# A change to a kernel

A Trainium2 kernel in Tile for eight cores. Each change is traced through the code before it is run; then its result is given, and at the end why.

## The inputs

From the reference program:

~~~python
kernel_name = 'mk_macaron_d1_jaxref_r8_d34b66'
~~~

The reference program's inputs, by name, type and shape, before any split over the cores:

~~~text
L0_attn_hidden_states: bfloat16 [1, 2048, 512]
L0_attn_Wq: bfloat16 [4096, 512]
L0_attn_Wk: bfloat16 [1024, 512]
L0_attn_Wv: bfloat16 [1024, 512]
L0_attn_Wo: bfloat16 [512, 4096]
L0_attn_Wg: bfloat16 [4096, 512]
L0_attn_Win: bfloat16 [32, 512]
L0_attn_dt_bias: bfloat16 [32]
L0_attn_A_log_bias: bfloat16 [32]
L0_attn_gnorm_w: bfloat16 [128]
L0_ffn_router_weight: bfloat16 [64, 512]
L0_ffn_router_bias: bfloat16 [64]
L0_ffn_expert_bias: bfloat16 [64, 512]
~~~

## The kernel

This version passes the check below.

~~~python
import numpy as np
import ml_dtypes
import concourse.bass as bass
import concourse.tile as tile
from concourse import mybir
BF = mybir.dt.bfloat16
F32 = mybir.dt.float32
ACT = mybir.ActivationFunctionType
ALU = mybir.AluOpType
PSUM = bass.MemoryType.PSUM
DRAM = bass.MemoryType.DRAM
GROUPS = [list(range(8))]
CORES = ("core_a", "core_b", "hbm")
P = 128
HID = 512
L = 2048
NCH = 16
NH = 4
def input_shard_spec():
    return {
        "L0_attn_Wq": (CORES, None),
        "L0_attn_Wk": (CORES, None),
        "L0_attn_Wv": (CORES, None),
        "L0_attn_Wg": (CORES, None),
        "L0_attn_Win": (CORES, None),
        "L0_attn_dt_bias": (CORES,),
        "L0_attn_A_log_bias": (CORES,),
        "L0_attn_Wo": (None, CORES),
    }
def _tables():
    inv = 1.0 / 10000.0 ** (np.arange(0, P, 2, dtype=np.float32) / P)
    ang = np.arange(L, dtype=np.float32)[None, :] * inv.astype(np.float32)[:, None]
    cos = np.concatenate([np.cos(ang), np.cos(ang)], 0)
    sin = np.concatenate([-np.sin(ang), np.sin(ang)], 0)
    idx = np.arange(P)
    b16 = lambda a: np.ascontiguousarray(a.astype(ml_dtypes.bfloat16))
    sel = np.zeros((P, 8, P), np.float32)
    for n in range(8):
        for s in range(8):
            for t in range(16):
                sel[s * 16 + t, n, n * 16 + t] = 1.0
    return dict(
        cs=b16(np.stack([cos, sin], 1)),
        ident=b16(np.eye(P)),
        ident32=np.eye(P, dtype=np.float32),
        ones=b16(np.full((P, P), 1.0 / P)),
        sel=b16(sel),
        tri=(idx[:, None] <= idx[None, :]).astype(np.float32),
        one32=np.ones((P, P), np.float32),
        mask=np.where(idx[None, :] >= idx[:, None], 0.0, -1e30).astype(np.float32),
    )
def kernel(tc: tile.TileContext, ins: dict, outs: list) -> None:
    from contextlib import ExitStack
    nc = tc.nc
    out = outs[0]
    x_d = ins["L0_attn_hidden_states"]
    with ExitStack() as es:
        const = es.enter_context(tc.tile_pool(name="const", bufs=1))
        big = es.enter_context(tc.tile_pool(name="big", bufs=1))
        work = es.enter_context(tc.tile_pool(name="work", bufs=2))
        small = es.enter_context(tc.tile_pool(name="small", bufs=4))
        psum = es.enter_context(tc.tile_pool(name="psum", bufs=1, space=PSUM))
        dram = es.enter_context(tc.tile_pool(name="dram", bufs=1, space=DRAM))
        def pst(tag, bufs, shape=(P, 512), dt=F32):
            return psum.tile(list(shape), dt, name="ps_" + tag, tag=tag, bufs=bufs)
        ET = mybir.EngineType
        es.enter_context(
            tc.manual_schedule(engines={ET.Activation, ET.PE, ET.DVE, ET.Pool})
        )
        nc.scalar.preload_act_table_set("natural_log_exp_and_others")
        pid = nc.sync.partition_id()
        xv = x_d.rearrange("o (a n r t) h -> (o r) a n t h", a=2, n=8, r=8, t=16)
        xb = []
        for a in range(2):
            t = big.tile([P, HID], BF, name=f"xb{a}")
            nc.sync.dma_start(
                out=t[:],
                in_=xv[bass.ds(pid, 1), a].rearrange("o n t h -> (o n) t h"),
            )
            xb.append(t)
        tab = _tables()
        def load_const(name, dt, q):
            arr = tab[name]
            d = nc.inline_tensor(arr, name=f"c_{name}")
            t = const.tile(list(arr.shape), dt, name=name)
            q.dma_start(out=t[:], in_=d[:])
            return t
        def load_in(name, shape, src, q=nc.sync):
            t = const.tile(shape, BF, name=name)
            q.dma_start(out=t[:], in_=src)
            return t
        def load_w(key, rows):
            nt = rows // P
            tag = {"Wq": "ktok", "Wg": "vtok", "Wo": "gate"}.get(key, "raw_" + key)
            t = big.tile([P, nt, HID], BF, name="raw_" + key, tag=tag, bufs=4 if tag == "gate" else 1)
            nc.sync.dma_start(
                out=t[:], in_=ins["L0_attn_" + key].rearrange("(a p) h -> p a h", p=P)
            )
            return t
        ident = load_const("ident", BF, nc.gpsimd)
        rw = load_in("rw", [64, HID], ins["L0_ffn_router_weight"][:, :])
        rb = load_in("rb", [1, 64], ins["L0_ffn_router_bias"][:].unsqueeze(0))
        eb = load_in("eb", [64, HID], ins["L0_ffn_expert_bias"][:, :])
        wv = load_w("Wv", 128)
        win = load_in("raw_Win", [NH, HID], ins["L0_attn_Win"][:, :])
        wk = load_w("Wk", 128)
        wq = load_w("Wq", 512)
        wg = load_w("Wg", 512)
        gw = load_in("gw", [P, 1], ins["L0_attn_gnorm_w"][:].unsqueeze(1))
        alog = load_in("alog", [P, NH], ins["L0_attn_A_log_bias"][:].partition_broadcast(P))
        dtb = load_in("dtb", [P, NH], ins["L0_attn_dt_bias"][:].partition_broadcast(P))
        wo = load_w("Wo", 512)
        tri = load_const("tri", F32, nc.gpsimd)
        one32 = load_const("one32", F32, nc.gpsimd)
        ident32 = load_const("ident32", F32, nc.gpsimd)
        ones = load_const("ones", BF, nc.gpsimd)
        mask = load_const("mask", F32, nc.gpsimd)
        cs_t = load_const("cs", BF, nc.sync)
        sel = load_const("sel", BF, nc.sync)
        onesrow = const.tile([1, P], BF, name="onesrow")
        nc.vector.memset(onesrow[:], 1.0)
        eps = const.tile([P, 1], F32, name="eps")
        nc.vector.memset(eps[:], 1e-5)
        sl = lambda i: slice(i * P, (i + 1) * P)
        rot = [0]
        def alt(shape=(P, 512), dt=F32):
            tags = [("y", 2), ("s", 1), ("c", 1), ("ss", 1), ("y", 2), ("o", 1)]
            t = tags[rot[0] % 6]
            rot[0] += 1
            return pst(t[0], t[1], shape, dt)
        rwT = const.tile([P, 4, 64], BF, name="rwT")
        pt = alt((P, 4, 64), BF)
        for kt in range(4):
            nc.tensor.transpose(pt[:, kt, :], rw[:, sl(kt)], ident[:64, :64])
        nc.scalar.copy(rwT[:], pt[:])
        def ln_stats(src, nm, n=P):
            st = small.tile([P, 6], F32, name="st", tag="st")
            nc.vector.bn_stats(st[:n], src)
            mv = small.tile([P, 2], F32, name="mv", tag="mv")
            nc.vector.bn_aggr(mv[:n], st[:n])
            rs = small.tile([P, 1], F32, name="rs", tag="rs")
            nc.scalar.activation(rs[:n], mv[:n, 1:2], ACT.Ln, bias=eps[:n])
            nc.scalar.activation(rs[:n], rs[:n], ACT.Exp, scale=-0.5)
            return mv, rs
        def normed_T(src, mv, rs, dst, n=P):
            h = work.tile([P, HID], BF, name="h", tag="h")
            nc.vector.tensor_scalar(
                h[:n], src, mv[:n, 0:1], rs[:n], op0=ALU.subtract, op1=ALU.mult
            )
            p = pst("proj", 2, (P, 4, P), BF)
            for kt in range(4):
                nc.tensor.transpose(p[:, kt, :n], h[:n, sl(kt)], ident[:n, :n])
            nc.vector.tensor_copy(dst, p[:, :, :n])
        def ffn_steps(src, dst, n=P):
            mv, rs = ln_stats(src, "f", n)
            yield
            hT = work.tile([P, 4, P], BF, name="hT", tag="hT")
            normed_T(src, mv, rs, hT[:, :, :n], n)
            yield
            pl = pst("proj", 2, (P, 64))
            for kt in range(4):
                nc.tensor.matmul(
                    pl[:n], hT[:, kt, :n], rwT[:, kt, :], start=kt == 0, stop=False
                )
            nc.tensor.matmul(pl[:n], onesrow[:, :n], rb[:], start=False, stop=True)
            m8 = small.tile([P, 8], F32, name="m8", tag="m8")
            nc.vector.max(m8[:n], pl[:n])
            nm = small.tile([P, 1], F32, name="nm", tag="nm")
            nc.vector.tensor_scalar(nm[:n], m8[:n, 0:1], -1.0, None, op0=ALU.mult)
            ex = small.tile([P, 64], F32, name="ex", tag="ex", bufs=2)
            z = small.tile([P, 1], F32, name="z", tag="z")
            nc.scalar.activation(ex[:n], pl[:n], ACT.Exp, bias=nm[:n], accum_out=z[:n])
            yield
            w = small.tile([P, 64], BF, name="w", tag="w")
            ws = small.tile([P, 1], F32, name="ws", tag="ws")
            nc.vector.scalar_tensor_tensor(
                w[:n], pl[:n], m8[:n, 7:8], ex[:n], op0=ALU.is_ge, op1=ALU.mult,
                accum_out=ws[:n],
            )
            s2 = small.tile([P, 1], F32, name="s2", tag="s2")
            nc.vector.tensor_scalar(z[:n], z[:n], 2.0, None, op0=ALU.mult)
            nc.vector.reciprocal(s2[:n], z[:n])
            pw = pst("proj", 2, (64, P), BF)
            nc.tensor.transpose(pw[:, :n], w[:n], ident[:n, :n])
            wT = small.tile([64, P], BF, name="wT", tag="wT")
            nc.vector.tensor_copy(wT[:, :n], pw[:, :n])
            u = small.tile([P, 1], F32, name="u", tag="u")
            nc.vector.scalar_tensor_tensor(
                u[:n], ws[:n], s2[:n], rs[:n], op0=ALU.mult, op1=ALU.mult
            )
            c = small.tile([P, 1], F32, name="c", tag="c")
            nc.vector.tensor_scalar(
                c[:n], mv[:n, 0:1], u[:n], -1.0, op0=ALU.mult, op1=ALU.mult
            )
            nc.vector.tensor_scalar(u[:n], u[:n], 1.0, None, op0=ALU.add)
            t = work.tile([P, HID], F32, name="t", tag="fft", bufs=1)
            nc.vector.tensor_scalar(t[:n], src, u[:n], c[:n], op0=ALU.mult, op1=ALU.add)
            yield
            pm = pst("proj", 2)
            nc.tensor.matmul(pm[:n], wT[:, :n], eb[:], start=True, stop=True)
            nc.vector.scalar_tensor_tensor(
                dst, pm[:n], s2[:n], t[:n], op0=ALU.mult, op1=ALU.add
            )
        def exchange(cc, k, dst, src, pattern, repeat):
            kw = dict(repeat=pattern) if repeat else dict(rearrange=pattern)
            inc = cc.remote_dma_broadcast_einops(dst, src, remote_sem=cc.sems[k], **kw)
            cc.wait_inc(cc.sems[k], inc, acquire=[dst])
        evs = [big.tile([P, 8, 4, P], BF, name=f"ev{a}", tag=f"ev{a}") for a in range(2)]
        every = [big.tile([P, 4, 8, P], BF, name=f"hc{a}", tag=f"hc{a}") for a in range(2)]
        x1 = [big.tile([P, HID], F32, name=f"x1_{a}") for a in range(2)]
        x1c = big.tile([32, HID], F32, name="x1c")
        cc1 = es.enter_context(ExitStack())
        ccg = cc1.enter_context(
            tc.collective(replica_groups=GROUPS, shared_outs=[e[:] for e in evs], sems=2)
        )
        def pre(a):
            t = x1[a]
            yield from ffn_steps(xb[a][:], t[:])
            mv, rs = ln_stats(t[:], "n")
            yield
            hn = work.tile([P, 4, P], BF, name="hn", tag="hn")
            normed_T(t[:], mv, rs, hn[:])
            exchange(ccg, a, evs[a][:], hn[:], "R p k f -> S p R k f", True)
            yield
        def wT4(dst, srcs, scale=None):
            p = alt((P, 4, P), BF)
            for i, s in enumerate(srcs):
                nc.tensor.transpose(p[:, i, :], s, ident[:])
            if scale is None:
                nc.scalar.copy(dst, p[:])
            else:
                nc.scalar.activation(dst, p[:], ACT.Copy, scale=scale)
        wvT = const.tile([P, 4, 132], BF, name="wvT")
        wkT = const.tile([P, 4, P], BF, name="wkT")
        wgT = const.tile([P, NH, 4, P], BF, name="wgT")
        wqT = const.tile([P, NH, 4, P], BF, name="wqT")
        woT = const.tile([P, NH, HID], BF, name="woT")
        gw32 = const.tile([P, 1], F32, name="gw32")
        nA = const.tile([P, NH], F32, name="nA")
        def w_v():
            wT4(wvT[:, :, 0:P], [wv[:, 0, sl(k)] for k in range(4)])
            pw_ = alt((P, 4, NH), BF)
            for kt in range(4):
                nc.tensor.transpose(pw_[:, kt, :], win[:, sl(kt)], ident[:NH, :NH])
            nc.scalar.copy(wvT[:, :, P : P + NH], pw_[:])
        def w_k():
            wT4(wkT[:], [wk[:, 0, sl(k)] for k in range(4)])
        def w_g(h):
            wT4(wgT[:, h], [wg[:, h, sl(k)] for k in range(4)])
        def w_q(h):
            wT4(wqT[:, h], [wq[:, h, sl(k)] for k in range(4)])
        def w_o(h):
            wT4(
                woT[:, h, :].rearrange("p (a b) -> p a b", a=4),
                [wo[:, k, sl(h)] for k in range(4)],
                gw32[:],
            )
        A = pre(0)
        next(A)
        next(A)
        next(A)
        w_v()
        w_k()
        w_q(0)
        next(A)
        w_q(1)
        w_q(2)
        next(A)
        B = pre(1)
        w_q(3)
        w_g(0)
        next(A)
        next(B)
        w_g(1)
        w_g(2)
        next(B)
        w_g(3)
        nc.vector.tensor_copy(gw32[:], gw[:])
        nc.scalar.activation(nA[:], alog[:], ACT.Exp)
        nc.vector.tensor_scalar(nA[:], nA[:], -1.0, None, op0=ALU.mult)
        next(B)
        next(B)
        next(B)
        def hcopy(a):
            for kt in range(4):
                nc.vector.tensor_copy(
                    every[a][:, kt].rearrange("p n (r t) -> p n r t", r=8),
                    evs[a][:, :, kt, :].rearrange("p r (n t) -> p n r t", n=8),
                )
        recv = [big.tile([P, 8, HID], BF, name=f"recv{a}") for a in range(2)]
        gate, qT, qe, vw, dec = {}, {}, {}, {}, {}
        ktok = big.tile([P, NCH, P], BF, name="ktok", tag="ktok")
        vtok = big.tile([P, NCH, P], BF, name="vtok", tag="vtok")
        bcol = big.tile([P, NCH, NH], F32, name="bcol")
        cdec = big.tile([P, NCH, NH], F32, name="cdec")
        wcol = big.tile([P, NCH, NH], F32, name="wcol")
        def grp(g, kt):
            n0 = (g % 2) * 64
            return evs[g // 2][:, :, kt, n0 : n0 + 64].rearrange(
                "p r (n t) -> p n r t", n=4
            )
        def v_dt(half):
            ev = every[half]
            zt = small.tile([P, 8, NH], F32, name="zt", tag="zt", bufs=2)
            for n2 in range(4):
                p = alt((P, 2, 256))
                for j in range(2):
                    n = n2 * 2 + j
                    for kt in range(4):
                        nc.tensor.matmul(
                            p[:, j, 0:132],
                            ev[:, kt, n, :],
                            wvT[:, kt, :],
                            start=kt == 0,
                            stop=kt == 3,
                        )
                c0 = half * 8 + n2 * 2
                nc.scalar.copy(vtok[:, c0 : c0 + 2, :], p[:, :, 0:P])
                nc.vector.tensor_tensor(
                    zt[:, n2 * 2 : n2 * 2 + 2, :],
                    p[:, :, P : P + NH],
                    dtb[:].unsqueeze(1).broadcast_to([P, 2, NH]),
                    op=ALU.add,
                )
            s32 = lambda nm: small.tile([P, 8, NH], F32, name=nm, tag=nm, bufs=2)
            yield
            na = s32("na")
            nc.vector.scalar_tensor_tensor(
                na[:], zt[:], -1.0, zt[:], op0=ALU.mult, op1=ALU.min
            )
            nc.scalar.activation(na[:], na[:], ACT.Exp)
            nc.scalar.activation(na[:], na[:], ACT.Ln, bias=1.0)
            dt = s32("dt")
            nc.vector.scalar_tensor_tensor(
                dt[:], zt[:], 0.0, na[:], op0=ALU.max, op1=ALU.add
            )
            g = s32("g")
            nc.vector.tensor_tensor(
                g[:], dt[:], nA[:].unsqueeze(1).broadcast_to([P, 8, NH]), op=ALU.mult
            )
            nc.vector.tensor_scalar(dt[:], dt[:], 1e-18, None, op0=ALU.max)
            yield
            pg = alt((P, 2, 32))
            gf = g[:].rearrange("p a b -> p (a b)")
            nc.tensor.matmul(pg[:, 0, :], tri[:], gf, start=True, stop=True)
            nc.tensor.matmul(pg[:, 1, :], one32[:], gf, start=True, stop=True)
            hs = slice(half * 8, half * 8 + 8)
            nc.scalar.activation(dt[:], dt[:], ACT.Ln)
            nc.scalar.activation(
                cdec[:, hs, :].rearrange("p a b -> p (a b)"), pg[:, 1, :], ACT.Exp
            )
            Gc = s32("Gc")
            Gf = Gc[:].rearrange("p a b -> p (a b)")
            nc.vector.tensor_copy(Gf, pg[:, 0, :])
            nc.vector.tensor_tensor(bcol[:, hs, :], dt[:], Gc[:], op=ALU.subtract)
            wl = s32("wl")
            nc.vector.tensor_tensor(
                wl[:].rearrange("p a b -> p (a b)"), pg[:, 1, :],
                bcol[:, hs, :].rearrange("p a b -> p (a b)"), op=ALU.add
            )
            nc.scalar.activation(wcol[:, hs, :], wl[:], ACT.Exp)
            yield
            pr = alt((32, P))
            nc.tensor.transpose(pr[:], Gf, ident32[:])
            grow = small.tile([32, P], F32, name="grow", tag="grow", bufs=1)
            nc.vector.tensor_copy(grow[:], pr[:])
            erow = small.tile([32, P], BF, name="erow", tag="erow", bufs=1)
            nc.scalar.activation(erow[:], pr[:], ACT.Exp)
            gd = dram.tile([32, P], F32, name=f"gd{half}")
            ed = dram.tile([32, P], BF, name=f"ed{half}")
            nc.sync.dma_start(out=gd[:], in_=grow[:])
            nc.sync.dma_start(out=ed[:], in_=erow[:])
            gb[half] = (gd, ed)
        def fetch(pair, which, store):
            if pair >= NCH // 2:
                return
            src = gb[pair // 4][which]
            rs = slice((pair % 4) * 8, (pair % 4) * 8 + 8)
            t = work.tile(
                [P, 8 * P], (F32, BF)[which], name=("Gb", "eGb")[which], tag=("Gb", "eGb")[which]
            )
            nc.sync.dma_start(
                out=t[:], in_=src[rs, :].rearrange("a b -> (a b)").partition_broadcast(P)
            )
            store[pair] = t[:].rearrange("p (n h i) -> p n h i", n=2, h=NH)
        def gate_mm(g, h):
            if g not in gate:
                gate[g] = big.tile([P, NH, 512], BF, name="gate", tag="gate", bufs=4)
            p = alt()
            for kt in range(4):
                nc.tensor.matmul(
                    p[:], wgT[:, h, kt, :], grp(g, kt), start=kt == 0, stop=kt == 3
                )
            return g, h, p
        def gate_act(g, h, p):
            nc.scalar.activation(gate[g][:, h, :], p[:], ACT.Silu)
        def gate_unit(g, h):
            gate_act(*gate_mm(g, h))
        def qk_unit(g, h, early=False):
            if g not in qT:
                qT[g] = big.tile([P, NH + 1, 512], BF, name="qT", tag="qT", bufs=3)
            raw = work.tile([P, 512], BF, name="raw", tag="raw", bufs=4)
            sw = work.tile([P, 512], BF, name="sw", tag="sw", bufs=4)
            p = alt() if early else pst("proj", 2)
            for kt in range(4):
                w = wkT[:, kt, :] if h == 4 else wqT[:, h, kt, :]
                nc.tensor.matmul(p[:], w, grp(g, kt), start=kt == 0, stop=kt == 3)
            nc.scalar.copy(raw[:], p[:])
            nc.sync.dma_start(out=sw[0:64], in_=raw[64:128])
            nc.sync.dma_start(out=sw[64:128], in_=raw[0:64])
            return g, h, raw, sw
        def rope(unit):
            g, h, raw, sw = unit
            gs = slice(g * 512, (g + 1) * 512)
            nc.vector.tensor_tensor(raw[:], raw[:], cs_t[:, 0, gs], op=ALU.mult)
            nc.vector.tensor_tensor(sw[:], sw[:], cs_t[:, 1, gs], op=ALU.mult)
            nc.vector.tensor_tensor(qT[g][:, h, :], raw[:], sw[:], op=ALU.add)
        def k_transpose(g):
            p = pst("proj", 2, (P, 4, P), BF)
            for j in range(4):
                nc.tensor.transpose(p[:, j, :], qT[g][:, NH, sl(j)], ident[:])
            nc.vector.tensor_copy(ktok[:, g * 4 : g * 4 + 4, :], p[:])
        Gbs, eGbs, gms = {}, {}, {}
        gb = [None, None]
        def p_gm(c):
            if c >= NCH:
                return
            gm = work.tile([P, NH, P], F32, name="gm", tag="gm")
            nc.gpsimd.tensor_tensor(
                gm[:],
                Gbs[c // 2][:, c % 2],
                mask[:].unsqueeze(1).broadcast_to([P, NH, P]),
                op=ALU.add,
            )
            gms[c] = gm
            if c % 2 == 1:
                fetch(c // 2 + 2, 0, Gbs)
        def a_dec(c):
            if c >= NCH:
                return
            gm = gms.pop(c)
            dec[c] = big.tile([P, NH, P], BF, name="dec", tag="dec", bufs=5)
            for h in range(NH):
                nc.scalar.activation(
                    dec[c][:, h, :], gm[:, h, :], ACT.Exp, bias=bcol[:, c, h : h + 1]
                )
        def p_vw(c):
            if c >= NCH - 1:
                return
            vw[c] = big.tile([P, NH, P], BF, name="vw", tag="vw", bufs=9)
            nc.gpsimd.tensor_tensor(
                vw[c][:],
                vtok[:, c, :].unsqueeze(1).broadcast_to([P, NH, P]),
                wcol[:, c, :].unsqueeze(2).broadcast_to([P, NH, P]),
                op=ALU.mult,
            )
        def p_qe(c):
            if c >= NCH:
                return
            if c > 0:
                qe[c] = big.tile([P, NH, P], BF, name="qe", tag="qe", bufs=3)
                nc.gpsimd.tensor_tensor(
                    qe[c][:],
                    qT[c // 4][:, 0:NH, sl(c % 4)],
                    eGbs[c // 2][:, c % 2],
                    op=ALU.mult,
                )
            if c % 2 == 1:
                fetch(c // 2 + 2, 1, eGbs)
        state = {}
        def t_scores(c):
            if c >= NCH:
                return
            cs = sl(c % 4)
            qt = qT[c // 4]
            ps = pst("s", 1, (P, NH, P))
            nc.tensor.matmul(ps[:], qt[:, NH, cs], qt[:, 0:NH, cs], start=True, stop=True)
            state["s", c] = ps
        def v_sd(c):
            if c >= NCH:
                return
            sd = work.tile([P, NH, P], BF, name="sd", tag="sd")
            nc.vector.tensor_tensor(sd[:], state.pop(("s", c))[:], dec[c][:], op=ALU.mult)
            state["sd", c] = sd
        def t_y(c):
            py = pst("y", 2, (P, NH, P))
            nc.tensor.matmul(
                py[:], vtok[:, c, :], state.pop(("sd", c))[:], start=True, stop=c == 0
            )
            if c > 0:
                sb = state["S"]
                for h in range(NH):
                    nc.tensor.matmul(
                        py[:, h, :], sb[:, h, :], qe[c][:, h, :], start=False, stop=h == NH - 1
                    )
            state["py", c] = py
        def t_cs(c):
            if c >= NCH - 1:
                return
            pc = pst("c", 1, (P, NH, P))
            nc.tensor.matmul(pc[:], ktok[:, c, :], vw[c][:], start=True, stop=True)
            state["pc"] = pc
        def p_S(c):
            if c >= NCH - 1 or c == 0:
                return
            tmp = work.tile([P, NH, P], F32, name="tmp", tag="tmp", bufs=1)
            nc.gpsimd.tensor_tensor(
                tmp[:],
                state["S"][:],
                cdec[:, c, :].unsqueeze(2).broadcast_to([P, NH, P]),
                op=ALU.mult,
            )
            state["tmp"] = tmp
        def v_S(c):
            if c >= NCH - 1:
                return
            pc = state.pop("pc")
            sb = work.tile([P, NH, P], BF, name="sb", tag="sb")
            if c == 0:
                nc.vector.tensor_copy(sb[:], pc[:])
            else:
                nc.vector.tensor_tensor(sb[:], pc[:], state.pop("tmp")[:], op=ALU.add)
            state["S"] = sb
        def a_sq(c):
            sq = work.tile([P, NH, P], BF, name="sq", tag="sq")
            nc.scalar.activation(sq[:], state["py", c][:], ACT.Square)
            state["sq", c] = sq
        def v_yg(c):
            yg = work.tile([P, NH, P], BF, name="yg", tag="yg")
            nc.vector.tensor_tensor(
                yg[:], state.pop(("py", c))[:], gate[c // 4][:, :, sl(c % 4)], op=ALU.mult
            )
            state["yg", c] = yg
        def t_ss(c):
            pss = pst("ss", 1, (P, NH, P))
            nc.tensor.matmul(
                pss[:], ones[:], state.pop(("sq", c))[:], start=True, stop=True
            )
            state["ss", c] = pss
        def a_rr(c):
            lt = work.tile([P, NH, P], F32, name="lt", tag="lt", bufs=1)
            nc.scalar.activation(lt[:], state.pop(("ss", c))[:], ACT.Ln, bias=eps[:])
            rr = work.tile([P, NH, P], BF, name="rr", tag="rr")
            nc.scalar.activation(rr[:], lt[:], ACT.Exp, scale=-0.5)
            state["rr", c] = rr
        def v_yn(c):
            if c < 0:
                return
            yg = state["yg", c]
            nc.vector.tensor_tensor(yg[:], yg[:], state.pop(("rr", c))[:], op=ALU.mult)
        def t_o(c):
            if c < 0:
                return
            yg = state.pop(("yg", c))
            po = pst("o", 1)
            for h in range(NH):
                nc.tensor.matmul(
                    po[:], yg[:, h, :], woT[:, h, :], start=h == 0, stop=h == NH - 1
                )
            state["po", c] = po
        def a_ob(c):
            if c < 0:
                return
            if c % 2 == 0:
                state["o"] = work.tile([P, 2, HID], BF, name="ob", tag="ob")
            nc.scalar.copy(state["o"][:, c % 2, :], state.pop(("po", c))[:])
        def send(c, lone=False):
            if c < 0 or (c % 2 == 0 and not lone):
                return
            n = c % 8
            lo = n if lone else n - 1
            exchange(
                cc,
                c - 7 if lone else c // 2,
                recv[c // 8][:, lo : n + 1, :],
                state["o"][:, lo % 2 : n % 2 + 1, :],
                "R (S t) c f -> S (R t) c f",
                False,
            )
        ov = out.rearrange("o (a n r t) h -> (o a) n t r h", a=2, n=8, r=8, t=16)
        def finish_steps(a, n0, n1, res, k):
            np_ = (n1 - n0) * 16
            pa = pst("proj", 2)
            for n in range(n0, n1):
                nc.tensor.matmul(
                    pa[:np_],
                    sel[:, n - n0, :np_],
                    recv[a][:, n, :],
                    start=n == n0,
                    stop=n == n1 - 1,
                )
            x2 = work.tile([P, HID], F32, name="x2", tag="x2", bufs=2)
            nc.vector.tensor_tensor(x2[:np_], pa[:np_], res, op=ALU.add)
            yield
            ob = work.tile([P, HID], BF, name="fo", tag="fo", bufs=2)
            yield from ffn_steps(x2[:np_], ob[:np_], np_)
            dst = fin[a][n0 * 16 : n1 * 16]
            exchange(cc, 9 + k, dst, ob[:np_], "R p f -> S p R f", True)
            for n in range(n0, n1):
                nc.sync.dma_start(out=ov[a, n], in_=fin[a][n * 16 : (n + 1) * 16])
            yield
        pend = []
        def step_unit(g, h):
            u = qk_unit(g, h, True)
            if len(pend) > 1:
                rope(pend.pop(0))
            pend.append(u)
        hcopy(0)
        step_unit(0, 4)
        va = v_dt(0)
        next(va)
        list(B)
        step_unit(0, 0)
        next(va)
        step_unit(0, 1)
        next(va)
        step_unit(0, 2)
        list(va)
        fetch(0, 0, Gbs)
        p_gm(0)
        p_gm(1)
        step_unit(0, 3)
        fetch(0, 1, eGbs)
        cc1.close()
        nc.sync.dma_start(out=x1c[:], in_=x1[1][96:128])
        step_unit(1, 4)
        fetch(1, 0, Gbs)
        a_dec(0)
        step_unit(1, 0)
        a_dec(1)
        step_unit(1, 1)
        p_gm(2)
        for c in range(8):
            p_vw(c)
        step_unit(1, 2)
        fetch(1, 1, eGbs)
        a_dec(2)
        hcopy(1)
        step_unit(1, 3)
        vb = v_dt(1)
        next(vb)
        next(vb)
        gates = [(g, h) for g in range(4) for h in range(NH)]
        ng = lambda: gate_unit(*gates.pop(0))
        gq = []
        for _ in range(1):
            gq.append(gate_mm(*gates.pop(0)))
        next(vb)
        gq.append(gate_mm(*gates.pop(0)))
        list(vb)
        gq.append(gate_mm(*gates.pop(0)))
        for u in gq:
            gate_act(*u)
        fin = [
            big.tile([P, 8, HID], BF, name=f"fin{a}", tag=f"hc{a}") for a in range(2)
        ]
        cc = es.enter_context(
            tc.collective(
                replica_groups=GROUPS,
                shared_outs=[t[:] for t in recv + fin],
                sems=12,
            )
        )
        p_gm(3)
        p_qe(0)
        p_qe(1)
        while pend:
            rope(pend.pop(0))
        for _ in range(3):
            ng()
        k_transpose(0)
        for h in range(NH):
            w_o(h)
            ng()
        t_scores(0)
        v_sd(0)
        for _ in range(3):
            ng()
        k_transpose(1)
        while gates:
            ng()
        units = [(g, h) for g in (2, 3) for h in (4, 0, 1, 2, 3)]
        nc.scalar.preload_act_table_set("natural_log_exp_and_others")
        pend = []
        fa = None
        done_k = []
        for c in range(NCH):
            t_y(c)
            t_scores(c + 1)
            t_cs(c)
            v_yn(c - 1)
            t_o(c - 1)
            p_S(c)
            a_sq(c)
            a_dec(c + 3)
            v_sd(c + 1)
            v_S(c)
            t_ss(c)
            a_ob(c - 1)
            send(c - 1)
            a_rr(c)
            v_yg(c)
            for u in pend:
                rope(u)
                if u[1] == 4:
                    done_k.append(u[0])
            pend = []
            if c < 10:
                pend.append(qk_unit(*units.pop(0)))
            if done_k and c % 4 == 2:
                k_transpose(done_k.pop(0))
            p_qe(c + 2)
            p_vw(c + 8)
            p_gm(c + 4)
            if c == 10:
                fa = finish_steps(0, 0, 8, x1[0][:], 0)
            if c >= 10:
                next(fa, None)
        list(fa)
        fb = finish_steps(1, 0, 6, x1[1][0:96], 1)
        fc = finish_steps(1, 6, 8, x1c[:], 2)
        c = NCH
        send(c - 2, True)
        v_yn(c - 1)
        next(fb)
        t_o(c - 1)
        a_ob(c - 1)
        send(c - 1, True)
        next(fb)
        next(fb)
        next(fb)
        next(fc)
        next(fb)
        next(fc)
        next(fb)
        list(fc)
        list(fb)
~~~

## The check

Each version is built for the chip and then run in the instruction-level simulator with its race detector on. The run must end, and the outputs must be finite and agree with the reference within bounds. A version can fail by a data race, a semaphore race, a deadlock, NaN or inf, wrong values, a read of memory that it has not written, or a refusal by the build. The simulator fills memory that was never written with NaN and refuses most reads of bytes that still belong to an earlier tile. Tile gives a tile its slot at its first write; tiles of one tag take their slots in the order in which the code first writes them, while other ready work may be reordered; a deadlock over slots is found when the kernel is built.

## Change 1, to the kernel above

~~~diff
--- before.py
+++ after.py
@@ -104,8 +104,8 @@
         wv = load_w("Wv", 128)
         win = load_in("raw_Win", [NH, HID], ins["L0_attn_Win"][:, :])
         wk = load_w("Wk", 128)
+        wg = load_w("Wg", 512)
         wq = load_w("Wq", 512)
-        wg = load_w("Wg", 512)
         gw = load_in("gw", [P, 1], ins["L0_attn_gnorm_w"][:].unsqueeze(1))
         alog = load_in("alog", [P, NH], ins["L0_attn_A_log_bias"][:].partition_broadcast(P))
         dtb = load_in("dtb", [P, NH], ins["L0_attn_dt_bias"][:].partition_broadcast(P))
@@ -150,7 +150,7 @@
             p = pst("proj", 2, (P, 4, P), BF)
             for kt in range(4):
                 nc.tensor.transpose(p[:, kt, :n], h[:n, sl(kt)], ident[:n, :n])
-            nc.vector.tensor_copy(dst, p[:, :, :n])
+            (nc.scalar.copy if n == P else nc.vector.tensor_copy)(dst, p[:, :, :n])
         def ffn_steps(src, dst, n=P):
             mv, rs = ln_stats(src, "f", n)
             yield
@@ -255,32 +255,29 @@
                 [wo[:, k, sl(h)] for k in range(4)],
                 gw32[:],
             )
-        A = pre(0)
-        next(A)
-        next(A)
-        next(A)
-        w_v()
-        w_k()
-        w_q(0)
-        next(A)
-        w_q(1)
-        w_q(2)
-        next(A)
-        B = pre(1)
-        w_q(3)
-        w_g(0)
-        next(A)
-        next(B)
-        w_g(1)
-        w_g(2)
-        next(B)
-        w_g(3)
+        A, B = pre(0), pre(1)
+        for fill in (
+            [],
+            [w_v, w_k],
+            [lambda: w_g(0), lambda: w_g(1)],
+            [lambda: w_g(2), lambda: w_g(3)],
+            [lambda: w_q(0), lambda: w_q(1)],
+        ):
+            next(A)
+            next(B)
+            for f in fill:
+                f()
+        list(A)
+        list(B)
+        nc.sync.dma_start(out=x1c[:], in_=x1[1][96:128])
         nc.vector.tensor_copy(gw32[:], gw[:])
         nc.scalar.activation(nA[:], alog[:], ACT.Exp)
         nc.vector.tensor_scalar(nA[:], nA[:], -1.0, None, op0=ALU.mult)
-        next(B)
-        next(B)
-        next(B)
+        for h in (2, 3):
+            w_q(h)
+        for h in range(NH):
+            w_o(h)
+        cc1.close()
         def hcopy(a):
             for kt in range(4):
                 nc.vector.tensor_copy(
@@ -299,31 +296,30 @@
             return evs[g // 2][:, :, kt, n0 : n0 + 64].rearrange(
                 "p r (n t) -> p n r t", n=4
             )
-        def v_dt(half):
-            ev = every[half]
-            zt = small.tile([P, 8, NH], F32, name="zt", tag="zt", bufs=2)
-            for n2 in range(4):
-                p = alt((P, 2, 256))
-                for j in range(2):
-                    n = n2 * 2 + j
-                    for kt in range(4):
-                        nc.tensor.matmul(
-                            p[:, j, 0:132],
-                            ev[:, kt, n, :],
-                            wvT[:, kt, :],
-                            start=kt == 0,
-                            stop=kt == 3,
-                        )
-                c0 = half * 8 + n2 * 2
-                nc.scalar.copy(vtok[:, c0 : c0 + 2, :], p[:, :, 0:P])
-                nc.vector.tensor_tensor(
-                    zt[:, n2 * 2 : n2 * 2 + 2, :],
-                    p[:, :, P : P + NH],
-                    dtb[:].unsqueeze(1).broadcast_to([P, 2, NH]),
-                    op=ALU.add,
-                )
-            s32 = lambda nm: small.tile([P, 8, NH], F32, name=nm, tag=nm, bufs=2)
-            yield
+        zt = small.tile([P, NCH, NH], F32, name="zt", tag="zt", bufs=1)
+        def v_dt(n2):
+            p = alt((P, 2, 256))
+            c0 = n2 * 2
+            for j in range(2):
+                for kt in range(4):
+                    nc.tensor.matmul(
+                        p[:, j, 0:132],
+                        every[c0 // 8][:, kt, c0 % 8 + j, :],
+                        wvT[:, kt, :],
+                        start=kt == 0,
+                        stop=kt == 3,
+                    )
+            nc.scalar.copy(vtok[:, c0 : c0 + 2, :], p[:, :, 0:P])
+            nc.vector.tensor_tensor(
+                zt[:, c0 : c0 + 2, :],
+                p[:, :, P : P + NH],
+                dtb[:].unsqueeze(1).broadcast_to([P, 2, NH]),
+                op=ALU.add,
+            )
+        def dt_chain():
+            W = NCH * NH
+            s32 = lambda nm: small.tile([P, NCH, NH], F32, name=nm, tag=nm, bufs=1)
+            fl = lambda t: t[:].rearrange("p a b -> p (a b)")
             na = s32("na")
             nc.vector.scalar_tensor_tensor(
                 na[:], zt[:], -1.0, zt[:], op0=ALU.mult, op1=ALU.min
@@ -336,46 +332,37 @@
             )
             g = s32("g")
             nc.vector.tensor_tensor(
-                g[:], dt[:], nA[:].unsqueeze(1).broadcast_to([P, 8, NH]), op=ALU.mult
+                g[:], dt[:], nA[:].unsqueeze(1).broadcast_to([P, NCH, NH]), op=ALU.mult
             )
             nc.vector.tensor_scalar(dt[:], dt[:], 1e-18, None, op0=ALU.max)
             yield
-            pg = alt((P, 2, 32))
-            gf = g[:].rearrange("p a b -> p (a b)")
-            nc.tensor.matmul(pg[:, 0, :], tri[:], gf, start=True, stop=True)
-            nc.tensor.matmul(pg[:, 1, :], one32[:], gf, start=True, stop=True)
-            hs = slice(half * 8, half * 8 + 8)
+            pg = alt((P, 2, W))
+            nc.tensor.matmul(pg[:, 0, :], tri[:], fl(g), start=True, stop=True)
+            Gc = s32("Gc")
+            nc.vector.tensor_copy(fl(Gc), pg[:, 0, :])
+            nc.tensor.matmul(pg[:, 1, :], one32[:], fl(g), start=True, stop=True)
             nc.scalar.activation(dt[:], dt[:], ACT.Ln)
-            nc.scalar.activation(
-                cdec[:, hs, :].rearrange("p a b -> p (a b)"), pg[:, 1, :], ACT.Exp
-            )
-            Gc = s32("Gc")
-            Gf = Gc[:].rearrange("p a b -> p (a b)")
-            nc.vector.tensor_copy(Gf, pg[:, 0, :])
-            nc.vector.tensor_tensor(bcol[:, hs, :], dt[:], Gc[:], op=ALU.subtract)
-            wl = s32("wl")
-            nc.vector.tensor_tensor(
-                wl[:].rearrange("p a b -> p (a b)"), pg[:, 1, :],
-                bcol[:, hs, :].rearrange("p a b -> p (a b)"), op=ALU.add
-            )
-            nc.scalar.activation(wcol[:, hs, :], wl[:], ACT.Exp)
-            yield
-            pr = alt((32, P))
-            nc.tensor.transpose(pr[:], Gf, ident32[:])
-            grow = small.tile([32, P], F32, name="grow", tag="grow", bufs=1)
+            nc.scalar.activation(fl(cdec), pg[:, 1, :], ACT.Exp)
+            yield
+            pr = alt((W, P))
+            nc.tensor.transpose(pr[:], fl(Gc), ident32[:])
+            grow = small.tile([W, P], F32, name="grow", tag="grow", bufs=1)
             nc.vector.tensor_copy(grow[:], pr[:])
-            erow = small.tile([32, P], BF, name="erow", tag="erow", bufs=1)
+            erow = small.tile([W, P], BF, name="erow", tag="erow", bufs=1)
             nc.scalar.activation(erow[:], pr[:], ACT.Exp)
-            gd = dram.tile([32, P], F32, name=f"gd{half}")
-            ed = dram.tile([32, P], BF, name=f"ed{half}")
             nc.sync.dma_start(out=gd[:], in_=grow[:])
             nc.sync.dma_start(out=ed[:], in_=erow[:])
-            gb[half] = (gd, ed)
+            nc.vector.tensor_tensor(bcol[:], dt[:], Gc[:], op=ALU.subtract)
+            wl = s32("wl")
+            nc.vector.tensor_tensor(fl(wl), pg[:, 1, :], fl(bcol), op=ALU.add)
+            nc.scalar.activation(wcol[:], wl[:], ACT.Exp)
+        gd = dram.tile([NCH * NH, P], F32, name="gd")
+        ed = dram.tile([NCH * NH, P], BF, name="ed")
         def fetch(pair, which, store):
             if pair >= NCH // 2:
                 return
-            src = gb[pair // 4][which]
-            rs = slice((pair % 4) * 8, (pair % 4) * 8 + 8)
+            src = (gd, ed)[which]
+            rs = slice(pair * 8, pair * 8 + 8)
             t = work.tile(
                 [P, 8 * P], (F32, BF)[which], name=("Gb", "eGb")[which], tag=("Gb", "eGb")[which]
             )
@@ -421,7 +408,6 @@
                 nc.tensor.transpose(p[:, j, :], qT[g][:, NH, sl(j)], ident[:])
             nc.vector.tensor_copy(ktok[:, g * 4 : g * 4 + 4, :], p[:])
         Gbs, eGbs, gms = {}, {}, {}
-        gb = [None, None]
         def p_gm(c):
             if c >= NCH:
                 return
@@ -447,7 +433,7 @@
         def p_vw(c):
             if c >= NCH - 1:
                 return
-            vw[c] = big.tile([P, NH, P], BF, name="vw", tag="vw", bufs=9)
+            vw[c] = big.tile([P, NH, P], BF, name="vw", tag="vw", bufs=6)
             nc.gpsimd.tensor_tensor(
                 vw[c][:],
                 vtok[:, c, :].unsqueeze(1).broadcast_to([P, NH, P]),
@@ -605,52 +591,20 @@
             if len(pend) > 1:
                 rope(pend.pop(0))
             pend.append(u)
+        gates = [(g, h) for g in range(4) for h in range(NH)]
+        def ng(n=1):
+            for _ in range(n):
+                gate_unit(*gates.pop(0))
         hcopy(0)
+        ng(2)
+        for n2 in range(4):
+            v_dt(n2)
+        ng(2)
+        hcopy(1)
+        ng(2)
         step_unit(0, 4)
-        va = v_dt(0)
-        next(va)
-        list(B)
-        step_unit(0, 0)
-        next(va)
-        step_unit(0, 1)
-        next(va)
-        step_unit(0, 2)
-        list(va)
-        fetch(0, 0, Gbs)
-        p_gm(0)
-        p_gm(1)
-        step_unit(0, 3)
-        fetch(0, 1, eGbs)
-        cc1.close()
-        nc.sync.dma_start(out=x1c[:], in_=x1[1][96:128])
-        step_unit(1, 4)
-        fetch(1, 0, Gbs)
-        a_dec(0)
-        step_unit(1, 0)
-        a_dec(1)
-        step_unit(1, 1)
-        p_gm(2)
-        for c in range(8):
-            p_vw(c)
-        step_unit(1, 2)
-        fetch(1, 1, eGbs)
-        a_dec(2)
-        hcopy(1)
-        step_unit(1, 3)
-        vb = v_dt(1)
-        next(vb)
-        next(vb)
-        gates = [(g, h) for g in range(4) for h in range(NH)]
-        ng = lambda: gate_unit(*gates.pop(0))
-        gq = []
-        for _ in range(1):
-            gq.append(gate_mm(*gates.pop(0)))
-        next(vb)
-        gq.append(gate_mm(*gates.pop(0)))
-        list(vb)
-        gq.append(gate_mm(*gates.pop(0)))
-        for u in gq:
-            gate_act(*u)
+        for n2 in range(4, 8):
+            v_dt(n2)
         fin = [
             big.tile([P, 8, HID], BF, name=f"fin{a}", tag=f"hc{a}") for a in range(2)
         ]
@@ -661,26 +615,46 @@
                 sems=12,
             )
         )
-        p_gm(3)
+        ng(5)
+        step_unit(0, 0)
+        ng(5)
+        nc.scalar.preload_act_table_set("natural_log_exp_and_others")
+        va = dt_chain()
+        next(va)
+        step_unit(0, 1)
+        step_unit(0, 2)
+        next(va)
+        step_unit(0, 3)
+        list(va)
+        for p_ in range(2):
+            fetch(p_, 0, Gbs)
+            fetch(p_, 1, eGbs)
+        for c in range(2):
+            p_vw(c)
+        p_gm(0)
+        p_gm(1)
+        step_unit(1, 4)
+        step_unit(1, 0)
+        p_vw(2)
+        p_vw(3)
+        step_unit(1, 1)
+        k_transpose(0)
+        t_scores(0)
+        a_dec(0)
+        step_unit(1, 2)
+        a_dec(1)
+        v_sd(0)
+        p_gm(2)
         p_qe(0)
         p_qe(1)
+        step_unit(1, 3)
+        a_dec(2)
+        p_gm(3)
+        p_vw(4)
         while pend:
             rope(pend.pop(0))
-        for _ in range(3):
-            ng()
-        k_transpose(0)
-        for h in range(NH):
-            w_o(h)
-            ng()
-        t_scores(0)
-        v_sd(0)
-        for _ in range(3):
-            ng()
         k_transpose(1)
-        while gates:
-            ng()
         units = [(g, h) for g in (2, 3) for h in (4, 0, 1, 2, 3)]
-        nc.scalar.preload_act_table_set("natural_log_exp_and_others")
         pend = []
         fa = None
         done_k = []
@@ -710,7 +684,7 @@
             if done_k and c % 4 == 2:
                 k_transpose(done_k.pop(0))
             p_qe(c + 2)
-            p_vw(c + 8)
+            p_vw(c + 5)
             p_gm(c + 4)
             if c == 10:
                 fa = finish_steps(0, 0, 8, x1[0][:], 0)
~~~

### Trace

1. Hunks in order.
- Load order: `raw_Wg` (tag `vtok`) is loaded before `raw_Wq` (tag `ktok`).
- `normed_T`: the PSUM evacuation moves from DVE to ACT when `n == P`.
- The prologue runs `A` and `B` in lockstep through five rounds with fills, then `list` on each. `x1c`, `w_q(2..3)`, all `w_o` and `cc1.close()` move here.
- `v_dt` handles one chunk pair per call. `dt_chain` covers all 16 chunks, with `zt`, `na`, `dt`, `g`, `Gc`, `wl` at bufs=1 and widths of 64.
- `gd`/`ed` become single [64,128] DRAM tiles, and `fetch` uses rows `pair*8`.
- `vw` goes from 9 to 6 buffers, with `p_vw(c + 5)` in the loop.
- The middle section is reordered: gates first, then dt, then rope, scores and decay.

2. Load reorder. `vtok` holds raw_Wg until `w_g(3)`, which is emitted in round 4, and `v_dt` writes the new `vtok` later. `ktok` holds raw_Wq until `w_q(3)`, after the rounds, and `k_transpose(0)` writes it much later. Both handovers run forward in the code.

3. ACT copy in `normed_T`. The source is a bf16 [P,4,P] PSUM tile and the destination is SBUF bf16. The Trainium skill's PSUM page gives ScalarE PSUM reads of any dtype at element alignment, so the operand is legal. When n = 96 or 32 the DVE form remains.

4. Lockstep rounds. Segments of `pre`, by yield:
- segment 1: `ln_stats`;
- segment 2: `normed_T` into hT;
- segment 3: `pl`, max, Exp;
- segment 4: `w`, `pw`, wT, `u`, `c`, then the write of `t`;
- segment 5: `pm`, then the STT that reads `t`, then the second `ln_stats`;
- segment 6: `hn` and the exchange.

The fill list has five entries, so rounds 1 to 5 each do `next(A)` then `next(B)`. The former code ran A's segment 5 before B's segment 1.

5. Two-buffer tags under lockstep. hT has 2 slots: A and B each take one, and segment 3 reads both. `h` has 2 slots: A and B take them in round 2, and A's segment 6 takes a third after PE transposes already emitted. `ex` has 2, one each. The four-buffer `small` tags see `st`, `mv`, `rs` used twice per generator, four in total. `proj` has 2: `pl` of A and B fill both in round 3. In round 4 A's `pw` needs `pl` of A released; its last reader is A's `w` STT, emitted just before `pw`. B's `pw` likewise waits on B's own STT, emitted just ahead of it. These fit.

6. Does `fft` fit? The line is `t = work.tile([P, HID], F32, name="t", tag="fft", bufs=1)`, one slot, unchanged by the diff. In round 4 A emits `nc.vector.tensor_scalar(t[:n], src, u[:n], c[:n], ...)` and takes the slot, then yields. B's round 4 then emits its own `tensor_scalar` into a second tile of tag `fft`. That first write needs A's `t` released. A's only reader is `nc.vector.scalar_tensor_tensor(dst, pm[:n], s2[:n], t[:n], ...)`, in segment 5, emitted in round 5 after B's write. Both instructions are on DVE.

7. Can DVE take A's reader earlier? The context opens `tc.manual_schedule(engines={ET.Activation, ET.PE, ET.DVE, ET.Pool})`, which names DVE. Its body is not printed, but its use with hand-interleaved generators reads as program order on the named engines. Then B's write stands ahead of A's STT in the DVE stream and waits for a release only that STT can give. Nothing between them rescues it: the round-4 fill is `w_g(2)`, `w_g(3)`, on PE and ACT. A's `pm` matmul cannot help, since the missing reader is the DVE instruction itself.

8. Is a similar overlap present elsewhere in the former code? At the tail, `fb` reaches its `t` write on its fifth `next`; `fc` then advances only to its `ln_stats`; `fb` reads `t` on its next call; only then does `list(fc)` write its `t`. That order keeps one `fft` tile live at a time. `fa` is drained by `list(fa)` before `fb` begins. So only the new lockstep holds two.

9. Remaining places. Gates: 2+2+2+5+5 = 16, matching the list. `raw_Wo` holds one of 4 `gate` slots, and `gate[3]` comes after every `w_o`, so its release precedes. `gw32` is written before `w_o`, and `nA` before `dt_chain`.

10. `dt_chain`: `pg` [P,2,64] fp32 is 512 bytes, one bank. The second matmul's start clears bits over the bank, not data, as the skill's PSUM page states, so column block 0 survives for `Gc`. `pr` is [64,128] and its identity is [128,128], matching the 128 input partitions. Pair 7 reads rows 56..63, in bounds. Row order chunk*4+head agrees with `n=2, h=NH`.

11. `vw`: chunks 0..4 are made before the loop and trip c makes c+5. At trip 0 that is the sixth tile. At trip 1 chunk 6 needs slot 0, released by `t_cs(0)`, already emitted. At trip 9 chunk 14 is the last, and later calls return. `Gb`/`eGb` hold pairs 0 and 1; pair 2 is fetched after `p_gm(1)` and `p_qe(1)`.

12. Collectives: `cc1.close()` follows both exchanges, and `cc` opens after all `every` reads by `v_dt`, before `fin` is written. The read of `x1[1][96:128]` follows its STT. No new fault shows here.

13. Weighing. The one finding is the single-slot `fft` tile held by A while B's earlier-ordered DVE write wants it. It is independent of timing and met in the prologue, while the kernel is built. The residual doubt is whether `manual_schedule` lets DVE reorder. The forecast is a slot deadlock.

Verdict before the run: it deadlocks (chance of passing: 5 in 100).

### Result

The version deadlocked.

~~~text
concourse.bass_interp.DeadlockException: Deadlock detected!
Tile t_308 (needed by I-309, InstTensorScalarPtr from kernel.py::197) is waiting for a slot of tag 'fft' of pool 'work' (bufs=1); all of that tag's slots are held by t_291.
If the tiles on a line above must be live at the same time, raise bufs= for their tag or give some of them another tag.
Core 0, ins I-324, InstTensorScalarPtr from kernel.py::201 deadlocked waiting for instruction I-309, InstTensorScalarPtr from kernel.py::197 to start in instruction I-324
Core 0, ins I-326, InstBNStats from kernel.py::138 deadlocked waiting for instruction I-324, InstTensorScalarPtr from kernel.py::201 to complete in instruction I-326
Core 0, ins I-328, InstBNStatsAggregate from kernel.py::140 deadlocked waiting for instruction I-326, InstBNStats from kernel.py::138 to complete in instruction I-328
Core 0, ins I-330, InstActivation from kernel.py::142 deadlocked waiting for instruction I-328, InstBNStatsAggregate from kernel.py::140 to complete in instruction I-330
Core 0, ins I-331, InstActivation from kernel.py::143 deadlocked waiting for instruction I-330, InstActivation from kernel.py::142 to complete in instruction I-331
Core 0, ins I-334, InstTensorScalarPtr from kernel.py::201 deadlocked waiting for instruction I-309, InstTensorScalarPtr from kernel.py::197 to complete in instruction I-334
Core 0, ins I-334, InstTensorScalarPtr from kernel.py::201 deadlocked waiting for instruction I-328, InstBNStatsAggregate from kernel.py::140 to start in instruction I-334
Core 0, ins I-336, InstBNStats from kernel.py::138 deadlocked waiting for instruction I-334, InstTensorScalarPtr from kernel.py::201 to complete in instruction I-336
Core 0, ins I-336, InstBNStats from kernel.py::138 deadlocked waiting for instruction I-326, InstBNStats from kernel.py::138 to start in instruction I-336
Core 0, ins I-338, InstBNStatsAggregate from kernels/tile_own_9b3d08
~~~

## Trying a fix

Steps 6 and 7 found this fault: t_291 is A's `fft` tile, t_308 is B's, I-309 (line 197) is B's `tensor_scalar`, and I-324 (line 201) is the reader behind it on DVE. The lockstep that the change wants needs a second slot.

~~~diff
--- before.py
+++ after.py
@@ -194,5 +194,5 @@
             )
             nc.vector.tensor_scalar(u[:n], u[:n], 1.0, None, op0=ALU.add)
-            t = work.tile([P, HID], F32, name="t", tag="fft", bufs=1)
+            t = work.tile([P, HID], F32, name="t", tag="fft", bufs=2)
             nc.vector.tensor_scalar(t[:n], src, u[:n], c[:n], op0=ALU.mult, op1=ALU.add)
             yield
~~~

Two generators hold two `fft` tiles at most, so B's write no longer waits for A's reader. The slot costs 2 KiB per partition; `vw` going from 9 to 6 buffers returned 3 KiB, and the doubled widths at bufs=1 cancel. A hidden risk is `alt` taking tag `s` between `t_scores(0)` and `v_sd(0)`, but the call there is number 50 from zero, tag `c`. A pass is likely. Chance of passing: 87 in 100.

The patched version passed the check.

The run confirms that a second `fft` slot lets the lockstep prologue be ordered and that no second fault hid behind the first in this check. It does not test any hunk alone, and the patched version was not run on a chip. The patch cures the fault and keeps the whole change. It gives up 2 KiB per partition. No other printed place needs mending.

## Why change 1 failed

The rule comes from the message: all slots of the tag are held, and the holder's last reader stands behind the new request in one engine's order. A slot is given at a tile's first write. B's first write stands before A's last read in the DVE order, so both tiles need a slot at once; had A's read stood between the two writes, one slot would have served.

In the kernel before the change, A's segments 5 and 6 are emitted before B's first `next`, so one `fft` tile was live at a time.

On a chip. The build stops while the instructions are being ordered, so no program exists and nothing reaches a chip.

The trace in hindsight. The forecast was right, and by the right cause. Step 6 decided it. Step 7 rested on an unprinted body of `manual_schedule` and took "program order on the named engines" as a guess. The message settles that doubt for these two instructions: I-324 waits for I-309 to start. The pass of the patched version agrees. Step 10 gives a reason that `Gc` does not need: in the changed `dt_chain` the copy of `pg[:, 0, :]` into `Gc` stands before the second matmul, so it does not depend on what that matmul's start leaves in the bank.

Recounted and holding: the 16 gates (2+2+2+5+5), `pg` at 512 bytes, `vw` with 5 tiles before the loop and chunk 14 the last, made at trip 9, and the tail order of `fb` and `fc` in step 8.

To carry over. When two generators that used to run one after the other are advanced in lockstep under a manual schedule, list every tile that lives across a yield and compare its `bufs` with the largest number of tiles of its tag that the emitted order keeps live at once, looking first at tags with `bufs=1`. Two generators in flight may still share one slot where the order puts the last use of one tile before the first write of the next, as the tail does with `fb` and `fc`.
